# A change to a kernel

A Trainium2 kernel in raw Bass. Each change is traced through the code before it is run; then its result is given, and at the end why.

## The inputs

From the reference program:

~~~python
kernel_name = 'mk_gnn_ffn_d4_gnn_r8_32a928'
~~~

The reference program's inputs, by name, type and shape:

~~~text
x: float32 [256, 768]
src: int32 [4096]
dst: int32 [4096]
edge_type_3: int32 [4096]
L0_gnn_query_embs: float32 [8, 64, 768]
L0_gnn_W_rel1: float32 [3, 768, 768]
L0_gnn_W_root1: float32 [768, 768]
L0_gnn_b1: float32 [768]
L0_gnn_W_rel2: float32 [3, 768, 768]
L0_gnn_W_root2: float32 [768, 768]
L0_gnn_b2: float32 [768]
L0_gnn_Wg: float32 [768, 1536]
L0_gnn_bg: float32 [768]
L0_gnn_Wq: float32 [768, 1536]
L0_gnn_bq: float32 [768]
L0_ffn_g1: float32 [768]
L0_ffn_b1: float32 [768]
L0_ffn_g2: float32 [768]
L0_ffn_b2: float32 [768]
L0_ffn_Wr: float32 [768]
L0_ffn_br: float32 []
L0_ffn_Wq: float32 [768, 768]
L0_ffn_bq: float32 [768]
L0_ffn_Wk: float32 [768, 768]
L0_ffn_bk: float32 [768]
L0_ffn_Wv: float32 [768, 768]
L0_ffn_bv: float32 [768]
L0_ffn_Wo: float32 [768, 768]
L0_ffn_bo: float32 [768]
L0_ffn_Wm: float32 [768, 768]
L0_ffn_bm: float32 [768]
L0_ffn_W1: float32 [768, 384]
L0_ffn_bf1: float32 [384]
L0_ffn_W2: float32 [384, 768]
L0_ffn_bf2: float32 [768]
L1_gnn_W1: float32 [768, 1024]
L1_gnn_a_src1: float32 [4, 256]
L1_gnn_a_dst1: float32 [4, 256]
L1_gnn_b1: float32 [1024]
L1_gnn_g1: float32 [1024]
L1_gnn_be1: float32 [1024]
L1_gnn_Wr1: float32 [768, 1024]
L1_gnn_br1: float32 [1024]
L1_gnn_W2: float32 [1024, 768]
L1_gnn_a_src2: float32 [1, 768]
L1_gnn_a_dst2: float32 [1, 768]
L1_gnn_b2: float32 [768]
L1_gnn_g2: float32 [768]
L1_gnn_be2: float32 [768]
L1_gnn_Wr2: float32 [1024, 768]
L1_gnn_br2: float32 [768]
L1_ffn_Wr: float32 [8, 768]
L1_ffn_Wi: float32 [8, 384, 768]
L1_ffn_bi: float32 [8, 384]
L1_ffn_Wo: float32 [8, 768, 384]
L1_ffn_bo: float32 [8, 768]
L2_gnn_W1: float32 [1024, 768]
L2_gnn_att_src1: float32 [8, 128]
L2_gnn_att_dst1: float32 [8, 128]
L2_gnn_b1: float32 [1024]
L2_gnn_W2: float32 [768, 1024]
L2_gnn_att_src2: float32 [1, 768]
L2_gnn_att_dst2: float32 [1, 768]
L2_gnn_b2: float32 [768]
L2_ffn_gate_w: float32 [8, 768]
L2_ffn_gate_b: float32 [8]
L2_ffn_W1: float32 [8, 768, 768]
L2_ffn_B1: float32 [8, 768]
L2_ffn_W3: float32 [8, 768, 768]
L2_ffn_B3: float32 [8, 768]
L2_ffn_W2: float32 [8, 384, 768]
L2_ffn_B2: float32 [8, 768]
L2_ffn_Ws1: float32 [768, 768]
L2_ffn_Bs1: float32 [768]
L2_ffn_Ws3: float32 [768, 768]
L2_ffn_Bs3: float32 [768]
L2_ffn_Ws2: float32 [384, 768]
L2_ffn_Bs2: float32 [768]
L3_gnn_W: float32 [64, 64]
L3_gnn_attn_l: float32 [1, 12, 64]
L3_gnn_attn_r: float32 [1, 12, 64]
L3_gnn_W_res: float32 [64, 64]
L3_ffn_W_qkv: float32 [2304, 768]
L3_ffn_b_qkv: float32 [2304]
L3_ffn_W_gate: float32 [8, 768]
L3_ffn_b_gate: float32 [8]
L3_ffn_A: float32 [8, 16, 768]
L3_ffn_B_lora: float32 [8, 2304, 16]
L3_ffn_W_proj: float32 [768, 768]
L3_ffn_b_proj: float32 [768]
~~~

## The kernel

This version passes the check below. Parts that the changes do not touch are left out, as marked.

~~~python
from contextlib import ExitStack
import concourse.bass as bass
from concourse import mybir
P = 128
F32 = mybir.dt.float32
BF16 = mybir.dt.bfloat16
FR = mybir.dt.float32r
I32 = mybir.dt.int32
I16 = mybir.dt.int16
ALU = mybir.AluOpType
ACT = mybir.ActivationFunctionType
AX = mybir.AxisListType
N = 256
D = 768
# ... lines 15 to 87 left out
class Sem:
# ... lines 89 to 93 left out
    def also(self, *name):
        if name:
            assert self.point.get(name, self.count) == self.count, name
            self.point[name] = self.count
        return self.handle, self.step
# ... lines 99 to 104 left out
class Port:
# ... lines 106 to 109 left out
    def wait_ge(self, sem, *name):
        assert name or sem is self.own
        if isinstance(self.e, Tally):
            return
        value = sem.point[name] if name else sem.count
        if value > self.seen.get(id(sem), 0):
            self.e.wait_ge(sem.handle, value)
            self.seen[id(sem)] = value
def build(nc, dr, out, qgr):
    ctx = ExitStack()
    with ctx:
# ... lines 121 to 124 left out
        PS = ctx.enter_context(nc.psum_tensor("PS", [P, 4096], F32))
# ... lines 126 to 131 left out
        X = sb("X", 1536)
        XN = sb("XN", 1536)
# ... lines 134 to 142 left out
        with nc.sbuf_tensor("pad", [P, 8192], F32), nc.sbuf_tensor("AS", [P, 3072], FR) as AS, \
                nc.sbuf_tensor("XS", [P, 3072], FR) as XS, nc.sbuf_tensor("GS", [P, 3072], FR) as GS:
# ... lines 145 to 150 left out
        pe, act, vec, pool = newsem("pe_done"), newsem("act_done"), newsem("vec_done"), newsem("pool_done")
# ... lines 152 to 154 left out
        x_in, cols_in, edges_in, query_in, lora_in, stored = (newsem(n, 16) for n in (
# ... lines 156 to 159 left out
        sems = [pe, act, vec, pool, hi, lo, log, *landed, *rowin, x_in, cols_in, edges_in, query_in, lora_in, stored,
                pick_in, qg_out, *gin, *qin]
        T, A, V, G, L = Port(pe), Port(act), Port(vec), Port(pool), Port()
        x3 = X[:, :].rearrange("p (m f) -> p m f", m=2)
        xn3 = XN[:, :].rearrange("p (m f) -> p m f", m=2)
        XT = XTt[:, :].rearrange("p (k n) -> p k n", k=KT)
        AhT = AhTt[:, :].rearrange("p (r k n) -> p r k n", r=3, k=2)
        L3, L13 = (t[:, :].rearrange("p (m s) -> p m s", m=2) for t in (LOGS, LOGS1))
        ASv, XSv, GSv = (v[:, :].rearrange("p (a k n) -> p a k n", a=2, k=6) for v in (AS, XS, GS))
        HSv = HS[:, :].rearrange("p (a k n) -> p a k n", a=2, k=8)
        GH = [GS[:, 1536 * i:1536 * (i + 1)].rearrange("p (a k n) -> p a k n", a=2, k=3) for i in range(2)]
        def col(name, i=0, n=None):
            a, w = COLS[name]
            return cp[:, a + i:a + i + (w - i if n is None else n)]
# ... lines 174 to 177 left out
        def sm(name, n):
            if name not in smalls:
                at = sum(k for _, k in smalls.values())
                assert at + n <= 2560
                smalls[name] = (at, n)
            at, k = smalls[name]
            assert k == n, name
            return SM[:, at:at + n]
        def sm2(name, n):
            return sm(name, 2 * n).rearrange("p (m e) -> p m e", m=2)
# ... lines 188 to 199 left out
        turn = [0]
        def bank_at(i, name, *free):
            for sem, *point in held.get(i, ()):
                T.wait_ge(sem, *point)
            held[i] = free
            bank_of[name] = i
            return banks[i]
        def bank(name, *free):
            turn[0] += 1
            return bank_at((turn[0] - 1) % 8, name, *free)
        def ps(*name):
            return banks[bank_of[name]]
# ... lines 212 to 230 left out
        def feed_vec(upto):
            for i in range(V.fed, upto):
                if TILES[i].low == "V":
                    V.wait_ge(hi, "w", i)
                    V.e.tensor_tensor(w_lo(i), w_raw(i), w_hi(i), ALU.subtract).then_inc(*lo("w", i))
            V.fed = max(V.fed, upto)
        def feed_pool(upto):
            for i in range(G.fed, upto):
                if TILES[i].low == "G":
                    G.wait_ge(hi, "w", i)
                    G.e.tensor_tensor(w_lo(i), w_raw(i), w_hi(i), ALU.subtract).then_inc(*log("w", i))
            G.fed = max(G.fed, upto)
        def load_units(upto):
            for u in range(L.fed, len(UNITS)):
# ... lines 245 to 247 left out
                src = dr[name] if index is None else dr[name][index]
# ... lines 249 to 251 left out
                L.e.dma_start(raw[u % NRAW][:, 0:w], src[:, j * UNIT:j * UNIT + w]).then_inc(*landed[u % NRAW](u))
# ... lines 253 to 259 left out
        def load_row(name, width, free=None, parts=None):
            if free is not None:
                L.wait_ge(*free)
# ... lines 263 to 279 left out
        def tr(o, i):
            n = i.shape[0]
            return T.e.transpose(o, i, ident[0:n, 0:n])
# ... lines 283 to 288 left out
        def pe_gemm_T(name, t0, f0, f1, xs, free, before=None, more=None, at_=None):
# ... lines 290 to 302 left out
        def pe_gemm_N(name, t0, kt, nn, xs, free, before=None, more=None, wide=512, c0=0):
# ... lines 304 to 330 left out
        def pe_lin8(name, t0, us, free, before, at_, between=None):
            for u in us:
                bs = [bank_at(at_[u][m], (name, u, m), free(u, m)) for m in range(2)]
                for k in range(8):
# ... lines 335 to 341 left out
                    for m in range(2):
                        ms = slice(m * P, (m + 1) * P)
                        ins = mm(bs[m][:, 0:256], three_N(wh, wl, (HSv[:, 0, k, ms], HSv[:, 1, k, ms])), k == 0, k == 7)
                        if k == 7:
                            ins.then_inc(*pe(name, u, m))
                            if m and j == 2:
                                pe.also("w", i)
                        elif m and j == 2:
                            ins.then_inc(*pe("w", i))
        def pe_to_T(name, src, kt, before, free, at_=None):
            if at_ is None:
                bs = [bank((name, 2 * j), *free(2 * j)) for j in range(kt // 2)]
            else:
                bs = [bank_at(at_[j], (name, 2 * j), *free(2 * j)) for j in range(kt // 2)]
            for m in range(2):
                before(m)
                for k in range(kt):
                    h = (k % 2) * 256
                    ins = tr(bs[k // 2][:, h + m * P:h + (m + 1) * P], src[:, m, k * P:(k + 1) * P])
                    if m and k % 2:
                        ins.then_inc(*pe(name, k - 1))
        def warm(name, n):
            b = bank(("warm", name), (pe, "warm", name))
            T.wait_ge(cols_in, "cols")
# ... lines 366 to 368 left out
        def two(b):
            return b[:, :].rearrange("p (k n) -> p k n", k=2)
        def fetch(name, f):
            A.wait_ge(vec, "tiny")
            A.e.activation(sm("fetch" + name, 1), sm("tiny", 1), f).then_inc(*act())
# ... lines 374 to 377 left out
        def act_upper(h, src, *name):
            A.e.activation(h, src, ACT.Copy).then_inc(*act("upper", *name))
        def vec_lower(l, src, h, *name):
            V.wait_ge(act, "upper", *name)
            V.e.tensor_tensor(l, src, h, ALU.subtract).then_inc(*vec("lower", *name))
        def act_gemm(t0, n, evac=None, f0=0):
            for f in range(f0, n):
                feed_act(ahead(t0 + f))
                if evac is not None:
                    A.wait_ge(pe, "w", t0 + f)
                    evac(f)
        def vec_gemm(t0, n, evac=None, f0=0):
            for f in range(f0, n):
                feed_vec(ahead(t0 + f))
                if evac is not None:
                    V.wait_ge(pe, "w", t0 + f)
                    evac(f)
        def act_gemm_N(name, t0, kt, nn, evac=None):
            for j, c in enumerate(range(0, nn, 256)):
                feed_act(ahead(t0 + j * (2 if kt == 6 else 1)))
                if evac is not None and (c % 512 or c + 256 >= nn):
                    for m in range(2):
                        evac(name, m, c - c % 512, c + 256)
        def vec_gemm_N(name, t0, kt, nn, evac):
            for j, c in enumerate(range(0, nn, 256)):
                feed_vec(ahead(t0 + j * (2 if kt == 6 else 1)))
# ... lines 404 to 410 left out
        def vec_stats(name, src, F, before):
            half = F // 2
            for m in range(2):
                before(m)
                for c in range(2):
                    V.e.bn_stats(sm((name, "st", m), 12)[:, 6 * c:6 * c + 6],
                                 src[:, m, c * half:(c + 1) * half]).then_inc(*vec())
        def xstat(name, m, c0, c1):
            V.wait_ge(vec)
            for c in range(c0 // 256, c1 // 256):
                V.e.bn_stats(sm((name, "st", m), 18)[:, 6 * c:6 * c + 6], x3[:, m, 256 * c:256 * (c + 1)]).then_inc(*vec())
        def vec_moments(name, n):
            ag, rs = sm2((name, "ag"), 2), sm((name, "rs"), 2)
            V.wait_ge(vec)
            for m in range(2):
                V.e.bn_aggr(ag[:, m, :], sm((name, "st", m), n)).then_inc(*vec(name, "moments", m))
            V.wait_ge(act, name, "sqrt")
            V.e.reciprocal(rs, rs).then_inc(*vec())
            V.wait_ge(vec)
        def act_sqrt(name, then=None):
            fetch(name, ACT.Sqrt)
            A.wait_ge(vec, name, "moments", 1)
            A.wait_ge(cols_in, "cols")
            A.e.activation(sm((name, "rs"), 2), sm2((name, "ag"), 2)[:, :, 1], ACT.Sqrt,
                           bias=col("eps")).then_inc(*act(name, "sqrt"))
            if then is not None:
                fetch(name + "then", then)
        def vec_norm(name, src, dst, F):
            ag, rs = sm2((name, "ag"), 2), sm((name, "rs"), 2)
            for m in range(2):
                V.e.tensor_scalar(dst[:, m, 0:F], src[:, m, 0:F], ag[:, m, 0:1], rs[:, m:m + 1],
                                  ALU.subtract, ALU.mult).then_inc(*vec(name, m))
        def vec_ln(name, src, dst, F, stats=None):
            if stats is not None:
# ... lines 445 to 450 stand in the diff
        dcode = wk(16832, a=32)
        NB = 10
        oh = [wk(at, a=512).bitcast(BF16) for at in (*range(3072, 6144, 512), *range(14592, 16640, 512))]
        zero = AhTt[:, 0:128].bitcast(BF16)
        qT = wk(0, k=6, n=512)
        qh, ql = (v[:, :].rearrange("p (k n) -> p k n", k=6) for v in (AS, XS))
        qgf = wk(14336, m=4, f=768)
        qgs = QS[:, :].rearrange("p (a m f) -> p a m f", a=2, m=4)
        Cr = wk(6144, r=3, m=2, n=256)
        Cj = wk(6144, j=6, n=256)
        Cn = wk(7680, n=512)
        Cn3 = Cn.rearrange("p (m s) -> p m s", m=2)
        gq = FIRST["gq"]
        def adj_sync():
# ... lines 465 to 469 left out
            L.e.dma_start(x3, dr["x"].rearrange("(m p) f -> p m f", p=P)).then_inc(*x_in("x"))
            L.e.dma_start(XN[:, 0:1024], dr["pick"]).then_inc(*pick_in("pick"))
            L.e.dma_start(cp[:, :], dr["cols"]).then_inc(*cols_in("cols"))
# ... lines 473 to 480 left out
            qg_out.also("qg")
        def adj_pe():
            b = bank_at(7, ("wake",), (pe, "wake"))
# ... lines 484 to 487 left out
            acc = [bank_at(j, ("acc", j), (act, "Cr", j)) for j in range(6)]
# ... lines 489 to 496 left out
            def queries(c, i0):
                i = gq + c // 128
                bs = [bank_at(i0 + j, ("qg", c, j), (vec, "qgf", c, j)) for j in range(2)]
# ... lines 500 to 510 left out
                for j in (i, i + 1):
                    pe.also("w", j)
# ... lines 513 to 517 left out
            T.wait_ge(cols_in, "cols")
            for r in range(3):
                b = bank_at(2 + r, ("ah", r), (vec if r == 1 else act, "ah", r))
                for k in range(2):
                    for m in range(2):
                        ins = tr(b[:, k * 256 + m * P:k * 256 + (m + 1) * P], Cr[:, r, m, k * P:(k + 1) * P])
                ins.then_inc(*pe("ah", r))
            pe_to_T("xT0", xn3, KT, lambda m: T.wait_ge(vec, "ln0", m),
                    lambda k: [(act if k == 2 else vec, "xT0", k)], (5, 6, 7))
            queries(512, 0)
            turn[0] = 2
        def adj_act():
            feed_act(gq + 2)
            A.wait_ge(query_in, "queries")
            for k in range(6):
                act_upper(qh[:, k, :], qT[:, k, :], "q", k)
# ... lines 534 to 537 left out
            act_sqrt("ln0")
# ... lines 539 to 541 left out
            def queries(c):
                for j in range(2):
                    A.wait_ge(vec, "qgf", c, j)
                    act_upper(qgs[:, 0, 2 * j:2 * j + 2, c:c + 256], qgf[:, 2 * j:2 * j + 2, c:c + 256], "qg", c, j)
# ... lines 546 to 553 left out
        def adj_vec():
            V.e.memset(AhTt[:, 0:128], 0.0).then_inc(*vec("zero"))
            V.e.memset(sm("eps2", 1), 1e-10).then_inc(*vec())
            V.e.memset(sm("tiny", 1), 1.0).then_inc(*vec("tiny"))
# ... lines 558 to 560 left out
            V.e.scalar_tensor_tensor(out=dcode, in0=ef[:, 64:96], scalar=256.0, in1=ef[:, 32:64],
                                     op0=ALU.mult, op1=ALU.add).then_inc(*vec())
# ... lines 563 to 576 left out
            vec_ln("ln0", x3, xn3, D, lambda m: V.wait_ge(x_in, "x"))
# ... lines 578 to 588 left out
            V.e.reciprocal(cnt, cnt).then_inc(*vec())
            V.wait_ge(vec)
            V.e.tensor_tensor(Cj, Cj, cnt.unsqueeze(2).broadcast_to((P, 6, 256)), ALU.mult).then_inc(*vec("Cj"))
# ... lines 592 to 634 left out
        def rgcn_pe(n):
            def aggregate(r, f):
# ... lines 637 to 643 left out
                ins.then_inc(*pe("ag" + n, r, f))
# ... lines 645 to 665 left out
            products(t0 + 6, bs, False, False, as_at, lambda k: T.wait_ge(vec, "lower", "ag" + n, 0, k - k % 2))
            for f in range(0, 6, 2):
                aggregate(2, f)
            products(t0 + 12, bs, False, False, gs_at, lambda k: T.wait_ge(vec, "lower", "ag" + n, 1, k - k % 2))
            products(t0 + 18, bs, False, True, xs_at, lambda k: T.wait_ge(vec, "lower", "ag" + n, 2, k - k % 2))
# ... lines 671 to 675 left out
        def rgcn_act(n):
            t0 = FIRST["root" + n]
            def x_in_(k):
                src = XT if n == "1" else hT
# ... lines 680 to 685 left out
            def aggregate(r, f):
                A.wait_ge(pe, "ag" + n, r, f)
                if n == "1" and r == 1:
                    A.wait_ge(vec, "lower", "qg", 512, 1)
                act_upper(pair_of(AG_IN[r], 0, f), two(ps("ag" + n, r, f)), "ag" + n, r, f)
# ... lines 691 to 708 left out
            for f in range(6):
# ... lines 710 to 715 left out
                A.e.activation(hT[:, f, :], ps("hid" + n, f // 2)[:, (f % 2) * 256:(f % 2) * 256 + 256], ACT.Relu,
                               bias=col("g0b" + n, f, 1)).then_inc(*act("hid" + n, f))
# ... lines 718 to 720 left out
        def rgcn_vec(n):
            t0 = FIRST["root" + n]
            def x_in_(k):
                src = XT if n == "1" else hT
                vec_lower(pair_of(XSv, 1, k), src[:, k:k + 2, :], pair_of(XSv, 0, k), "x" + n, k)
            def aggregate(r, f):
                vec_lower(pair_of(AG_IN[r], 1, f), two(ps("ag" + n, r, f)), pair_of(AG_IN[r], 0, f), "ag" + n, r, f)
# ... lines 728 to 905 left out
        def gate_vec(n):
# ... lines 907 to 924 left out
            def weigh(p, q):
# ... lines 926 to 928 left out
                V.e.tensor_tensor(SG[p % NSG][:, q // 2, 0:1024], SP[q], GQ[p // 4 % 2][:, 0:1024],
                                  ALU.mult).then_inc(*vec("prod" + n, p, q))
# ... lines 931 to 957 left out
            for c in range(0, 6, 2):
                V.wait_ge(act, "tanh" + n, c)
                V.e.tensor_tensor(tq[:, c:c + 2, :], tq[:, c:c + 2, :], hT[:, c:c + 2, :],
                                  ALU.subtract).then_inc(*vec())
            for f in range(6):
# ... lines 963 to 972 left out
                V.e.tensor_tensor(tq[:, f, :], tq[:, f, :], aT[:, f, :], ALU.mult).then_inc(*vec())
# ... lines 974 to 980 left out
        def gate_pool(n):
            qq_ = FIRST["qq" + n]
            for p in range(NPR):
# ... lines 984 to 986 left out
                G.e.tensor_tensor(s, s, GQ[p // 4 % 2][:, 1024:1536].unsqueeze(1).broadcast_to((P, 2, 512)),
                                  ALU.mult).then_inc(*pool("prod" + n, p, 1))
# ... lines 989 to 1034 left out
        def logs_counts():
            G.wait_ge(vec, "Cn")
            G.wait_ge(pe, "ah", 2)
            G.wait_ge(cols_in, "cols")
            G.e.tensor_scalar(LOGS[:, :], Cn, 0.0, BIG, ALU.is_equal, ALU.mult).then_inc(*pool())
# ... lines 1040 to 1043 left out
            for m in range(2):
                G.e.tensor_tensor(LE3[:, m, :], L3[:, m, m * P:(m + 1) * P], off, ALU.mult).then_inc(*pool())
# ... lines 1046 to 1077 left out
        def pair_pe(a, qTv, kTv, vv, free):
# ... lines 1079 to 1087 left out
            def spread(i):
                b = bank_at(7, (n + "rb", i), (act, n + "rb", i))
                T.wait_ge(vec, n + "rs", i)
# ... lines 1091 to 1114 left out
        def pair_exp(a, i):
# ... lines 1116 to 1119 left out
            for h in range(2):
                bv = ps(n + "sc", i, h).rearrange("p (m n) -> p m n", m=2)
                for m in range(2):
                    A.e.activation(a.E[i % 2][:, h, m, :], bv[:, m, :], ACT.Exp, bias=a.least[i % 2][:, 2 * h + m:2 * h + m + 1],
                                   scale=-1.0, accum_out=a.rs[i % 2][:, m, h:h + 1]).then_inc(*act(n + "E", i, h, m))
# ... lines 1125 to 1151 left out
        def pair_vec(a, keep=None):
            n = a.name
            def ctx(i):
# ... lines 1155 to 1158 left out
                V.e.tensor_tensor(a.CT[i % 2], ps(n + "cx", i)[:, 0:256], a.RB[i % 2], ALU.mult).then_inc(*vec(n + "ctx", i))
            def lower(i):
                vec_lower(XSv[:, 1, i, :], a.CT[i % 2], XSv[:, 0, i, :], n + "ctx", i)
            for i in range(6):
                r = a.rs[i % 2]
                V.wait_ge(act, n + "E", i, 1, 1)
                V.e.reciprocal(r, r).then_inc(*vec())
                if keep is not None:
                    V.wait_ge(vec)
                    V.e.tensor_tensor(r, r, keep.broadcast_to((P, 2, 2)), ALU.mult).then_inc(*vec())
# ... lines 1169 to 1203 left out
        def l0ffn_pe():
# ... lines 1205 to 1209 left out
            mm(zb[:, 0:256], [(col("f0Wr", k, 1).broadcast_to((P, P)), nT[:, k, :]) for k in range(6)]).then_inc(*pe("z0"))
# ... lines 1211 to 1269 left out
            pe_to_T("nT1", xn3, KT, lambda m: T.wait_ge(vec, "f0c", m), lambda k: [(vec if k == 2 else act, "nT1", k)])
# ... lines 1271 to 1274 left out
        def affine_act(name, g, be, after=None):
# ... lines 1276 to 1289 left out
        def affine_vec(name, g, be, after=None):
# ... lines 1291 to 1299 left out
        def l0ffn_act():
# ... lines 1301 to 1305 left out
            A.e.activation(sm(("f0b", "rs"), 2), sm2(("f0a", "ag"), 2)[:, :, 1], ACT.Sqrt,
                           bias=sm("eps2", 1), scale=1.00001).then_inc(*act("f0b", "sqrt"))
            A.e.activation(sm(("f0a", "rs"), 2), sm2(("f0a", "ag"), 2)[:, :, 1], ACT.Sqrt,
                           bias=col("eps")).then_inc(*act("f0a", "sqrt"))
# ... lines 1310 to 1314 left out
            act_gemm(fq, 6, lambda f: A.e.activation(f0qA[:, f, :], ps("f0q", f)[:, 0:256], ACT.Identity,
                                                     bias=sm("f0bq8", 6)[:, f:f + 1], scale=-0.125).then_inc(*act("f0q", f)))
            act_gemm(fk, 6, lambda f: A.e.activation(f0kA[:, f, :], ps("f0k", f)[:, 0:256], ACT.Identity,
                                                     bias=col("f0bk", f, 1)).then_inc(*act("f0k", f)))
# ... lines 1319 to 1338 left out
        def l0ffn_vec():
            feed_vec(fq + NPAIR - 1)
            ag, once, twice = sm2(("f0a", "ag"), 2), sm(("f0a", "rs"), 2), sm(("f0b", "rs"), 2)
# ... lines 1342 to 1452 left out
            G.e.tensor_tensor(GSv[:, 1, :, :], mixT, GSv[:, 0, :, :], ALU.subtract).then_inc(*pool("lower", "mix"))
# ... lines 1454 to 1470 left out
        def gat_pe(g, row_of, xl_there, at=nothing):
            n, H, C = g.name, g.H, g.C
# ... lines 1473 to 1511 left out
        def gat_act(g, at=nothing):
            n, H = g.name, g.H
# ... lines 1514 to 1548 left out
        def weights_sums(g, m, h0, h1):
            dv = g.den[:, m, h0:h1]
            V.wait_ge(act, g.name + "exp", h1 - 1)
            V.e.tensor_scalar(dv, dv, 1e-16, None, ALU.add).then_inc(*vec())
            V.wait_ge(vec)
            V.e.reciprocal(dv, dv).then_inc(*vec())
        def gat_vec(g, evac, at=nothing):
            n, H, C = g.name, g.H, g.C
# ... lines 1557 to 1653 left out
        def one_leave(g, m, evac):
# ... lines 1655 to 1658 left out
            V.e.reciprocal(g.den[:, m, :], g.den[:, m, :]).then_inc(*vec())
# ... lines 1660 to 1664 left out
        def scale_add(dst, src, C, before):
            def f(m, h0, h1, c0, c1, p, den):
                before()
                for h in range(h0, h1):
                    a = h * C + c0
                    o = (h - h0) * C
                    V.e.scalar_tensor_tensor(out=dst[:, m, a:a + c1 - c0], in0=p[:, o:o + c1 - c0],
                                             scalar=den[:, h:h + 1], in1=src(m, slice(a, a + c1 - c0)),
                                             op0=ALU.mult, op1=ALU.add).then_inc(*vec())
            return f
        def xs_pe(name):
            pe_to_T(name + "T", xn3, KT, lambda m: T.wait_ge(vec, name, m), lambda k: [(vec, "lower", name, k)])
        def xs_act(name):
            for k in range(0, 6, 2):
                A.wait_ge(pe, name + "T", k)
                act_upper(pair_of(XSv, 0, k), two(ps(name + "T", k)), name, k)
        def xs_vec(name):
            for k in range(0, 6, 2):
                V.wait_ge(pe, name + "T", k)
                vec_lower(pair_of(XSv, 1, k), two(ps(name + "T", k)), pair_of(XSv, 0, k), name, k)
        def xt_pool(name):
            for k in range(0, 6, 2):
                G.wait_ge(vec, "lower", name, k)
                G.e.tensor_tensor(XT[:, k:k + 2, :], pair_of(XSv, 0, k), pair_of(XSv, 1, k), ALU.add).then_inc(*pool(name + "T", k))
# ... lines 1689 to 1713 left out
        def l1gnn_pe():
# ... lines 1715 to 1726 left out
            pe_to_T("h1T", g1o, 8, lambda m: T.wait_ge(vec, "g1ln", m), lambda k: [(act, "h1", k)], (0, 1, 2, 3))
# ... lines 1728 to 1778 left out
        def l1gnn_act():
# ... lines 1780 to 1783 left out
            def skip(f0, f1):
                act_gemm(wr1, f1, lambda f: A.e.activation(
                    rT[:, f, :], ps("g1r", f)[:, 0:256], ACT.Identity, bias=col("g1br1", f, 1)).then_inc(*act("g1r", f)), f0)
# ... lines 1787 to 1794 left out
            for k in range(0, 8, 2):
                A.wait_ge(pe, "h1T", k)
                for i in range(2):
                    A.e.activation(h1T[:, k + i, :], two(ps("h1T", k))[:, i, :], ACT.Relu, bias=col("g1be1", k + i, 1),
                                   scale=col("g1g1", k + i, 1)).then_inc(*act())
# ... lines 1800 to 1810 left out
        def l1gnn_vec():
# ... lines 1812 to 1820 left out
            def add_stat(m, h0, h1, c0, c1, p, den):
                add(m, h0, h1, c0, c1, p, den)
                V.wait_ge(vec)
                V.e.bn_stats(sm(("g1ln", "st", m), 12)[:, 3 * h0:3 * h0 + 6],
                             g1o[:, m, h0 * 256:h1 * 256]).then_inc(*vec())
# ... lines 1826 to 1829 left out
            for k in range(0, 8, 2):
                V.wait_ge(act, "h1", k)
# ... lines 1832 to 1859 left out
            ag, rr = sm2(("g1l2", "ag"), 2), sm(("g1l2", "rs"), 2)
            V.wait_ge(*row_sem("g1g2"))
            for m in range(2):
                V.e.scalar_tensor_tensor(out=g1o2[:, m, :], in0=g1o2[:, m, :], scalar=ag[:, m, 0:1],
                                         in1=row("g1g2")[:, 0:768], op0=ALU.subtract, op1=ALU.mult).then_inc(*vec("g1g2", m))
            V.wait_ge(vec)
            for m in range(2):
                V.e.scalar_tensor_tensor(out=x3[:, m, :], in0=g1o2[:, m, :], scalar=rr[:, m:m + 1], in1=x3[:, m, :],
                                         op0=ALU.mult, op1=ALU.add).then_inc(*vec("g1x", m))
# ... lines 1869 to 1874 left out
        def l1gnn_pool():
            for n in ("g1br2", "g1be2"):
                G.wait_ge(*row_sem(n))
                for m in range(2):
# ... lines 1879 to 1881 left out
                    G.e.tensor_tensor(x3[:, m, :], x3[:, m, :], row(n)[:, 0:768], ALU.add).then_inc(*pool(n, m))
# ... lines 1883 to 1892 left out
        def top2_rank(name, val, n, m):
# ... lines 1894 to 1901 left out
            V.e.tensor_tensor(q[:, m, :, :], q[:, m, :, :], lt8[:, 0:n, 0:n], ALU.mult).then_inc(*vec())
# ... lines 1903 to 1917 left out
        def vec_less8(name, z):
# ... lines 1919 to 1922 left out
            V.e.tensor_tensor(z, z, mx.unsqueeze(2).broadcast_to((P, 2, 8)), ALU.subtract).then_inc(*vec(name + "less"))
# ... lines 1924 to 1929 left out
        def vec_norm8(name, z):
# ... lines 1931 to 1934 left out
            V.e.reciprocal(s, s).then_inc(*vec())
            V.wait_ge(vec)
            V.e.tensor_tensor(z, z, s.unsqueeze(2).broadcast_to((P, 2, 8)), ALU.mult).then_inc(*vec())
# ... lines 1938 to 1992 left out
        def l1ffn_act():
            act_sqrt("f1a", ACT.Gelu)
            xs_act("f1a")
            for e in range(8):
                def gelu(k):
                    if e:
                        A.wait_ge(vec, "lower", "gelu", e - 1, k)
                    A.e.activation(gtmp[:, k, :], ps(("f1u", e), k)[:, 0:256], ACT.Gelu,
                                   bias=col("f1bi", e * 3 + k, 1)).then_inc(*act("gelu", e, k))
# ... lines 2002 to 2011 left out
        def l1ffn_vec():
            vec_ln("f1a", x3, xn3, D)
            xs_vec("f1a")
            def down(e):
                def out_(name, m, c0, c1):
# ... lines 2017 to 2020 left out
                    V.e.scalar_tensor_tensor(out=xv, in0=n_out(name, c0, c1, m), scalar=lg[:, m, e:e + 1], in1=xv,
                                             op0=ALU.mult, op1=ALU.add).then_inc(*vec("f1d", e, c0, m))
# ... lines 2023 to 2025 left out
            def route(part_):
# ... lines 2027 to 2034 left out
                else:
                    V.wait_ge(act, "f1exp")
                    V.e.tensor_tensor(lg, lg, sm2("f1sel", 8), ALU.mult).then_inc(*vec())
# ... lines 2038 to 2101 left out
        def l2gnn_act():
# ... lines 2103 to 2110 left out
            for k in range(0, 8, 2):
                A.wait_ge(pe, "h2T", k)
                A.e.activation(HSv[:, 0, k:k + 2, :], two(ps("h2T", k)), ACT.Relu).then_inc(*act("h2", k))
# ... lines 2114 to 2116 left out
        def l2gnn_vec():
# ... lines 2118 to 2120 left out
            def h2_lower(k):
                V.wait_ge(pe, "h2T", k)
                V.wait_ge(act, "h2", k)
                V.e.scalar_tensor_tensor(out=HSv[:, 1, k:k + 2, :], in0=two(ps("h2T", k)), scalar=0.0,
                                         in1=HSv[:, 0, k:k + 2, :], op0=ALU.max, op1=ALU.subtract).then_inc(*vec("lower", "h2", k))
# ... lines 2126 to 2133 left out
            for u in range(3):
# ... lines 2135 to 2137 left out
                if u == 1:
                    V.wait_ge(*row_sem("g2b2"))
                    V.e.tensor_tensor(x3, x3, bcast2("g2b2"), ALU.add).then_inc(*vec("g2x"))
            one_vec(gat2b)
            add = scale_add(x3, lambda m, c: x3[:, m, c], 768, lambda: V.wait_ge(vec, "g2x"))
# ... lines 2143 to 2177 left out
        def l2ffn_act():
            act_sqrt("f2a")
            xs_act("f2a")
            for e in range(9):
                i = e % 2
                def first(f):
# ... lines 2184 to 2186 left out
                    A.e.activation(hb[i][:, f, :], ps(("f2a", e), f)[:, 0:256], ACT.Identity,
                                   bias=b1).then_inc(*act("f2h", e, f))
# ... lines 2189 to 2207 left out
        def l2ffn_vec():
            vec_ln("f2a", x3, xn3, D)
            xs_vec("f2a")
            def down(e):
                def out_(name, m, c0, c1):
# ... lines 2213 to 2216 left out
                    if e < 8:
                        V.e.scalar_tensor_tensor(out=xv, in0=n_out(name, c0, c1, m), scalar=comb9[:, m, e:e + 1], in1=xv,
                                                 op0=ALU.mult, op1=ALU.add).then_inc(*vec("f2d", e, c0, m))
# ... lines 2220 to 2224 left out
            def route(f):
                if f == 0:
                    V.wait_ge(act, "f2exp")
                    vec_norm8("f2", sc8)
                    V.e.tensor_tensor(sg, sc8, col("f2gb").unsqueeze(1).broadcast_to((P, 2, 8)), ALU.add).then_inc(*vec())
# ... lines 2230 to 2235 left out
                elif f == 3:
                    keep = top2_pick("f2grp", 4)
                    V.e.tensor_scalar(keep, keep, 1.0, -BIG, ALU.subtract, ALU.mult).then_inc(*vec())
# ... lines 2239 to 2245 left out
                else:
# ... lines 2247 to 2249 left out
                    V.e.tensor_tensor(comb9[:, :, 0:8], sc8, sel, ALU.mult).then_inc(*vec("f2comb"))
            for e in range(9):
# ... lines 2252 to 2264 left out
                def second(f):
                    b3 = col("f2Bs3", f, 1) if e == 8 else col("f2B3", e * 6 + f, 1)
                    V.wait_ge(act, "f2h", e, f)
                    V.e.scalar_tensor_tensor(out=hb[i][:, f, :], in0=ps(("f2b", e), f)[:, 0:256], scalar=b3,
                                             in1=hb[i][:, f, :], op0=ALU.add, op1=ALU.mult).then_inc(*vec("f2h3", e, f))
# ... lines 2270 to 2276 left out
                def gated(ks, k):
# ... lines 2278 to 2280 left out
                    V.e.scalar_tensor_tensor(out=hl[:, ks, :], in0=hl[:, ks, :], scalar=1.0, in1=hg[:, ks, :],
                                             op0=ALU.add, op1=ALU.mult).then_inc(*vec())
                    V.wait_ge(vec)
                    V.wait_ge(act, "f2sig", e)
                    V.e.tensor_tensor(hl[:, ks, :], hl[:, ks, :], sgb[i][:, ks, :], ALU.mult).then_inc(*vec("f2g", e, k))
                vec_gemm(f2("b", e), 6, second)
                if e < 8:
# ... lines 2288 to 2290 left out
                    vec_lower(GH[i][:, 1, :, :], hl, GH[i][:, 0, :, :], "f2g", e, 2)
                    for k in range(2):
                        vec.also("lower", "f2g", e, k)
                else:
                    for k in range(3):
                        vec_lower(GH[0][:, 1, k, :], hl[:, k, :], GH[0][:, 0, k, :], "f2g", 8, k)
# ... lines 2297 to 2302 left out
        res = wk(1536, m=2, f=768)
        BD = col("g3BD")
        g3o = wk(3072, m=2, f=768)
        gat3 = Gat("g3_", 12, 64, ft, 4608, L3, (4, 5, 6, 7))
        VB = sm("g3VB", 24)
# ... lines 2308 to 2311 left out
        def l3gnn_pe():
            b = bank(("VB",), (act, "VB"))
            mm(b[:, 0:24], [(col("g3WD"), col("g3al"))]).then_inc(*pe("VB"))
            warm("g3a", WARM[4])
            pe_to_T("g3T", xn3, KT, lambda m: T.wait_ge(vec, "g3a", m), lambda k: [(act if k == 2 else vec, "g3T", k)],
# ... lines 2317 to 2320 left out
            b = bank_at(3, ("g3_ad",), (vec, "g3_dots"))
# ... lines 2322 to 2327 left out
            def features(i):
                if i == 0:
                    for m in range(2):
                        for k in range(6):
                            if k % 2 == 0:
                                b = bank_at(2 + 3 * m + k // 2, ("ft", m, k), (act, "ft", m, k), (vec, "res", m, k))
# ... lines 2334 to 2336 left out
            gat_pe(gat3, row_of, lambda: T.wait_ge(act, "ft", 1, 4), features)
            turn[0] = 0
        def ft_part(m, k):
            pv = ps("ft", m, k).rearrange("p (k a n) -> p k a n", k=2, a=2)
            c0 = k * P
            return ([v[:, m, c0:c0 + 256].rearrange("p (k n) -> p k n", k=2) for v in (ft, res)],
                    [pv[:, :, a, :] for a in range(2)])
        def l3gnn_act():
            A.wait_ge(pe, "VB")
            act_copy(VB, ps("VB")[:, 0:24], "VB")
            act_sqrt("g3a")
            A.wait_ge(pe, "g3T", 2)
            act_copy(XT[:, 2:4, :], two(ps("g3T", 2)), "g3T", 2)
            fetch("g3exp", ACT.Exp)
# ... lines 2351 to 2353 left out
                        for k in range(0, 6, 2):
                            A.wait_ge(pe, "ft", m, k)
                            A.wait_ge(vec, "f2d", 8, 512, 1)
                            to, of = ft_part(m, k)
                            act_copy(to[0], of[0], "ft", m, k)
            gat_act(gat3, features)
        def l3gnn_vec():
            vec_ln("g3a", x3, xn3, D)
            for k in (0, 4):
                V.wait_ge(pe, "g3T", k)
                vec_copy(XT[:, k:k + 2, :], two(ps("g3T", k)), "g3T", k)
# ... lines 2365 to 2371 stand in the diff
                            V.wait_ge(act, "ft", m, k)
                            to, of = ft_part(m, k)
                            vec_copy(to[1], of[1], "res", m, k)
            def out_(m, h0, h1, c0, c1, p, den):
                n = h1 - h0
# ... lines 2377 to 2390 stand in the diff
        f3qA, f3kA = wk(512, k=6, n=256), wk(2048, k=6, n=256)
        f3vA = wk(3584, m=2, f=768)
        att3 = Pairs("f3", [wk(5120, n=1024), wk(6144, n=1024)], [wk(7168, n=1024), wk(8192, n=1024)],
                     [wk(9216 + 256 * i, n=256) for i in range(2)], [wk(9728 + 256 * i, n=256) for i in range(2)])
        pr = sm2("f3pr", 8)
        def l3ffn_sync():
            load_units(zq + 15)
            load_row("f3bv", 768, (vec, "g2b_rows"))
            load_units(zq + 24)
            load_row("f3bp", 768, (vec, "g2x"))
            L.wait_ge(vec, "y", 0, 1)
            L.wait_ge(vec, "y", 512, 1)
            L.e.dma_start(out.rearrange("(m p) f -> p m f", p=P), x3).then_inc(*stored("out"))
# ... lines 2404 to 2410 stand in the diff
                T.wait_ge(lo, "w", zq + f)
                if f == 0:
                    T.wait_ge(vec, "lower", "f3a", 4)
                wh, wl = w_hi(zq + f), w_lo(zq + f)
                for k in range(6):
                    ks = slice(k * P, (k + 1) * P)
                    ins = mm(o, three_T(wh[:, ks], wl[:, ks], xs_at(k)), k == 0 and f % 2 == 0, False, True)
                ins.then_inc(*pe("w", zq + f))
            q_base(0)
            q_base(1)
            logits_pe("f3z", "f3gw", "f3a")
            T.wait_ge(lora_in, "lora")
            for m in range(2):
                b = bank(("ad", m), (vec, "ad", m))
# ... lines 2425 to 2428 left out
            b = bank(("adT",), (vec, "adT"))
            for m in range(2):
                T.wait_ge(vec, "ad", m)
                ins = tr(b[:, m * P:(m + 1) * P], ad[:, m, :])
# ... lines 2433 to 2438 left out
            pe_gemm_T("f3k", zk, 0, 6, xs_at, lambda f: (act, "f3k", f), None,
                      lambda f: [(LB[:, 768 + f * P:768 + (f + 1) * P], adT)], (4, 5, 6, 7))
            def there(i):
                T.wait_ge(act, "f3q", i)
                T.wait_ge(act, "f3k", i)
            for i in range(2):
                pair_scores(att3, i, f3qA, f3kA, there)
            turn[0] = 4
            pe_gemm_N("f3v", zv, 6, 768, xs_at, lambda c, m: (vec, "f3v", c, m), None,
                      lambda m, c0, c1: [(adT[:, m * P:(m + 1) * P], LB[:, 1536 + c0:1536 + c1])])
            T.wait_ge(vec, "f3v", 512, 1)
            pair_pe(att3, f3qA, f3kA, f3vA, there)
# ... lines 2451 to 2460 stand in the diff
            A.wait_ge(pe, "f3q")
            A.wait_ge(vec, "f3bq8")
            for f in range(6):
                A.e.activation(f3qA[:, f, :], ps("f3q", f // 2)[:, (f % 2) * 256:(f % 2) * 256 + 256], ACT.Identity,
                               bias=sm("f3bq8", 6)[:, f:f + 1], scale=-0.125).then_inc(*act("f3q", f))
            act_gemm(zk, 6, lambda f: A.e.activation(f3kA[:, f, :], ps("f3k", f)[:, 0:256], ACT.Identity,
                                                     bias=col("f3bk", f, 1)).then_inc(*act("f3k", f)))
            fetch("f3exp", ACT.Exp)
            for i in range(2):
                feed_act(ahead(zv + 2 * i))
                pair_exp(att3, i)
            feed_act(ahead(zv + 4))
# ... lines 2473 to 2481 stand in the diff
                              ALU.add).then_inc(*vec("f3zraw"))
            vec_softmax8("f3", pr)
            vec_norm8("f3", pr)
            sel = vec_top2("f3", pr, 8)
            V.e.tensor_tensor(pr, pr, sel, ALU.mult).then_inc(*vec())
            V.wait_ge(vec)
            V.e.tensor_scalar(pr, pr, 2.0, None, ALU.mult).then_inc(*vec())
            V.wait_ge(vec)
            for m in range(2):
                V.wait_ge(pe, "ad", m)
                V.e.tensor_tensor(ad[:, m, :].rearrange("p (n r) -> p n r", n=8),
                                  ps("ad", m)[:, 0:P].rearrange("p (n r) -> p n r", n=8),
                                  pr[:, m, :].unsqueeze(2).broadcast_to((P, 8, 16)), ALU.mult).then_inc(*vec("ad", m))
            vec_gemm(zq, 6, None, 2)
            V.wait_ge(pe, "adT")
            vec_copy(adT, ps("adT")[:, 0:256], "adT")
            V.e.tensor_scalar(sm("f3bq8", 6), col("f3bq"), -0.125, None, ALU.mult).then_inc(*vec("f3bq8"))
            vec_gemm(zk, 6)
            V.wait_ge(*row_sem("f3bp"))
            V.e.tensor_tensor(x3, x3, bcast2("f3bp"), ALU.add).then_inc(*vec("f3x"))
# ... lines 2502 to 2507 left out
            feed_vec(ahead(zv))
            pair_least(att3, 0)
            pair_least(att3, 1)
            feed_vec(ahead(zv + 2))
            v_out(0, 512)
            feed_vec(ahead(zv + 4))
            v_out(512, 768)
            pair_vec(att3)
            def y_out(name, m, c0, c1):
                V.wait_ge(pe, name, c1 - 256, m)
                V.wait_ge(vec, "f3x")
                V.e.tensor_tensor(x3[:, m, c0:c1], x3[:, m, c0:c1], n_out(name, c0, c1, m), ALU.add).then_inc(*vec("y", c0, m))
            vec_gemm_N("f3y", zp, 6, 768, y_out)
        def l3ffn_pool():
            xt_pool("f3a")
# ... lines 2523 to 2533 left out
        def tensor_program(e):
            T.start(e)
            held.clear()
            turn[0] = 0
# ... lines 2538 to 2596 left out
def _lay(i):
# ... lines 2598 to 2609 left out
    def two(a, b, n):
        a, b = (v.reshape(P, -1, n * TILE) for v in (a, b))
        return np.stack([a, b], 2).reshape(P, -1)
# ... lines 2613 to 2702 left out
def kernel(**inputs):
# ... lines 2704 to 2707 left out
    dr = {k: nc.dram_tensor(k + "_in", v.shape, mybir.dt.from_np(v.dtype), kind="ExternalInput").ap()
# ... lines 2709 to 2714 left out
~~~

## The check

Each version is built for the chip and then run in the instruction-level simulator with its race detector on. The run must end, and the outputs must be finite and agree with the reference within bounds. A version can fail by a data race, a semaphore race, a deadlock, NaN or inf, wrong values, a read of memory that it has not written, or a refusal by the build. The simulator fills memory that was never written with NaN and refuses most reads of bytes that still belong to an earlier tile.

## Change 1, to the kernel above

~~~diff
--- before.py
+++ after.py
@@ -445,6 +445,44 @@
                 vec_stats(name, src, F, stats)
             vec_moments(name, 12 if stats is not None else 18)
             vec_norm(name, src, dst, F)
+        def half_ln(name, m, n=18):
+            V.wait_ge(vec)
+            V.e.bn_aggr(sm2((name, "ag"), 2)[:, m, :], sm((name, "st", m), n)).then_inc(*vec(name, "moments", m))
+        def half_sqrt(name, m):
+            A.wait_ge(vec, name, "moments", m)
+            A.wait_ge(cols_in, "cols")
+            A.e.activation(sm((name, "rs"), 2)[:, m:m + 1], sm2((name, "ag"), 2)[:, m, 1:2], ACT.Sqrt,
+                           bias=col("eps")).then_inc(*act(name, "sqrt", m))
+        def half_norm(name, m, src):
+            ag, rs = sm2((name, "ag"), 2), sm((name, "rs"), 2)
+            V.wait_ge(act, name, "sqrt", m)
+            V.e.reciprocal(rs[:, m:m + 1], rs[:, m:m + 1]).then_inc(*vec())
+            V.wait_ge(vec)
+            for i, (c0, c1) in enumerate(((0, 256), (256, D))):
+                V.e.tensor_scalar(xn3[:, m, c0:c1], src[:, m, c0:c1], ag[:, m, 0:1], rs[:, m:m + 1],
+                                  ALU.subtract, ALU.mult).then_inc(*vec(name, m, i))
+        def half_turn(name, m, at_=None):
+            for k in range(6):
+                if m == 0 and k % 2 == 0:
+                    free = (vec, "lower", name, k)
+                    bank((name + "T", k), free) if at_ is None else bank_at(at_[k // 2], (name + "T", k), free)
+                if k in (0, 2):
+                    T.wait_ge(vec, name, m, k // 2)
+                h = (k % 2) * 256
+                ins = tr(ps(name + "T", k - k % 2)[:, h + m * P:h + (m + 1) * P], xn3[:, m, k * P:(k + 1) * P])
+                if k % 2:
+                    ins.then_inc(*pe(name + "T", m, k - 1))
+        def half_of_bank(name, m, k):
+            return two(ps(name + "T", k))[:, :, m * P:(m + 1) * P]
+        def half_upper(name, m, k):
+            A.wait_ge(pe, name + "T", m, k)
+            act_upper(XSv[:, 0, k:k + 2, m * P:(m + 1) * P], half_of_bank(name, m, k), name, m, k)
+        def half_lower(name, m, k):
+            V.wait_ge(pe, name + "T", m, k)
+            vec_lower(XSv[:, 1, k:k + 2, m * P:(m + 1) * P], half_of_bank(name, m, k),
+                      XSv[:, 0, k:k + 2, m * P:(m + 1) * P], name, m, k)
+            if m:
+                vec.also("lower", name, k)
         ei = wk(16640, a=96).bitcast(I32)
         io16 = wk(16896, a=384).bitcast(I16)
         ef = wk(16736, a=96)
@@ -2365,7 +2403,17 @@
             V.wait_ge(pe, "g3_ad")
             V.e.tensor_scalar(gat3.ad, ps("g3_ad")[:, 0:24].rearrange("p (m h) -> p m h", m=2), 0.8, None,
                               ALU.mult).then_inc(*vec("g3_dots"))
+            def close(m, c0, c1):
+                V.wait_ge(vec)
+                V.e.tensor_tensor(g3o[:, m, c0:c1], g3o[:, m, c0:c1], res[:, m, c0:c1], ALU.add).then_inc(*vec())
+                V.wait_ge(vec)
+                V.e.scalar_tensor_tensor(out=x3[:, m, c0:c1], in0=g3o[:, m, c0:c1], scalar=0.0, in1=x3[:, m, c0:c1],
+                                         op0=ALU.max, op1=ALU.add).then_inc(*vec())
+                xstat("f3a", m, c0, c1)
             def residual(i):
+                if i == gat3.H + 1:
+                    for m in range(2):
+                        close(m, 0, 512)
                 if i == 1:
                     for m in range(2):
                         for k in range(0, 6, 2):
@@ -2377,14 +2425,10 @@
                 V.e.tensor_tensor(g3o[:, m, h0 * 64:h1 * 64].rearrange("p (h c) -> p h c", h=n),
                                   p.rearrange("p (h c) -> p h c", h=n),
                                   den[:, h0:h1].unsqueeze(2).broadcast_to((P, n, 64)), ALU.mult).then_inc(*vec())
+                if h1 == gat3.H:
+                    close(m, 512, 768)
+                    half_ln("f3a", m)
             gat_vec(gat3, out_, residual)
-            V.wait_ge(vec)
-            V.e.tensor_tensor(g3o, g3o, res, ALU.add).then_inc(*vec())
-            V.wait_ge(vec)
-            for m in range(2):
-                V.e.scalar_tensor_tensor(out=x3[:, m, :], in0=g3o[:, m, :], scalar=0.0, in1=x3[:, m, :],
-                                         op0=ALU.max, op1=ALU.add).then_inc(*vec("g3x", m))
-                xstat("f3a", m, 0, 768)
         zq, zk, zv, zp = (FIRST["f3" + n] for n in "qkvp")
         ad = wk(0, m=2, f=128)
         adT = wk(256, n=256)
@@ -2404,7 +2448,8 @@
             L.wait_ge(stored, "out")
         def l3ffn_pe():
             warm("f3a", WARM[4])
-            xs_pe("f3a")
+            for m in range(2):
+                half_turn("f3a", m)
             bs = [bank(("f3q", j), (act, "f3q", 2 * j + 1)) for j in range(3)]
             def q_base(f):
                 o = bs[f // 2][:, (f % 2) * 256:(f % 2) * 256 + 256]
@@ -2451,10 +2496,13 @@
             turn[0] = 0
             pe_gemm_N("f3y", zp, 6, 768, xs_at, lambda c, m: (vec, "y", c, m), lambda k: T.wait_ge(vec, "lower", "f3ctx", k))
         def l3ffn_act():
-            A.wait_ge(vec, "g3x", 1)
             feed_act(zq + NPAIR - 1)
-            act_sqrt("f3a")
-            xs_act("f3a")
+            fetch("f3a", ACT.Sqrt)
+            for m in range(2):
+                half_sqrt("f3a", m)
+            for m in range(2):
+                for k in range(0, 6, 2):
+                    half_upper("f3a", m, k)
             act_gemm(zq, 2)
             act_softmax8("f3", pr)
             act_gemm(zq, 6, None, 2)
@@ -2473,9 +2521,13 @@
             pair_act(att3, none)
             act_gemm_N("f3y", zp, 6, 768)
         def l3ffn_vec():
+            feed_vec(zq + 1)
+            for m in range(2):
+                half_norm("f3a", m, x3)
+            for m in range(2):
+                for k in range(0, 6, 2):
+                    half_lower("f3a", m, k)
             feed_vec(zq + NPAIR - 1)
-            vec_ln("f3a", x3, xn3, D)
-            xs_vec("f3a")
             vec_gemm(zq, 2)
             V.wait_ge(pe, "f3z")
             V.e.tensor_tensor(pr, logits("f3z"), col("f3gb").unsqueeze(1).broadcast_to((P, 2, 8)),
~~~

### Trace

1. The hunks in order.
- Hunk 1 adds per-half helpers: `half_ln`, `half_sqrt`, `half_norm`, `half_turn`, `half_of_bank`, `half_upper`, `half_lower`. They touch the smalls `ag`, `rs`, `st` of "f3a", `xn3`, three PSUM banks named ("f3aT", k), `XSv`, and semaphores `pe`, `act`, `vec`.
- Hunk 2 adds `close(m, c0, c1)` on `g3o`, `res`, `x3`, and calls it for columns 0:512 at `residual(gat3.H + 1)`.
- Hunk 3 calls `close(m, 512, 768)` and `half_ln` inside `out_` when `h1 == gat3.H`. It removes the whole-width tail and the point ("g3x", m).
- Hunk 4 replaces `xs_pe("f3a")` with `half_turn` for m = 0, 1.
- Hunk 5 drops `A.wait_ge(vec, "g3x", 1)` and uses `half_sqrt` and `half_upper`.
- Hunk 6 uses `half_norm` and `half_lower`, and splits the feed into `feed_vec(zq + 1)` before and `feed_vec(zq + NPAIR - 1)` after.

2. Banks in `half_turn`. For m = 0 and k = 0, 2, 4, `bank(...)` takes three banks in turn, as `pe_to_T` did with `kt // 2` = 3, so `turn` advances by the same count. Each bank's free point is (vec, "lower", "f3a", k). Call the banks B0, B2, B4. With `h = (k % 2) * 256`, the transposes write `h + m * P` onward:
- m = 0: k = 0 writes B0[0:128], k = 1 writes B0[256:384]; k = 2, 3 do the same in B2; k = 4, 5 in B4.
- m = 1: k = 0 writes B0[128:256], k = 1 writes B0[384:512]; likewise B2 and B4.
Both halves share each bank, on all 128 partitions, in disjoint columns.

3. PE increments. `if k % 2: ins.then_inc(*pe(name + "T", m, k - 1))` fires for both m. So ("f3aT", 0, 0) is posted after only the m = 0 writes to B0. In the old `pe_to_T` the condition was `if m and k % 2`, so a reader of a bank started only after both halves were written.

4. Readers of B0. `half_upper("f3a", 0, 0)` waits `A.wait_ge(pe, "f3aT", 0, 0)` and then ScalarE reads `two(B0)[:, :, 0:128]`. `half_lower("f3a", 0, 0)` waits on the same point and on (act, "upper", "f3a", 0, 0), then VectorE reads the same bytes.

5. Is the m = 1 write to B0 ordered against those reads? For m = 1 the `bank` call is skipped, since it sits under `if m == 0 and k % 2 == 0`. The only PE waits are `T.wait_ge(vec, name, m, k // 2)` at k = 0 and k = 2, that is (vec, "f3a", 1, 0) and (vec, "f3a", 1, 1), posted by `half_norm("f3a", 1, x3)`. What these points carry:
- `half_norm` m = 1 waits on (act, "f3a", "sqrt", 1).
- In `l3ffn_act` both `half_sqrt` calls come before every `half_upper`, so that point says nothing about the ScalarE reads of B0.
- In `l3ffn_vec` both `half_norm` calls come before every `half_lower`, so the VectorE reads come later than the point PE waits on.
In the other direction, `half_upper` (0, 0) waits only for ("f3aT", 0, 0), which precedes the m = 1 transposes. No chain joins the PE write of B0[128:256] to the ScalarE read of B0[0:128], or to the VectorE read of it. The Trainium skill, "PSUM — Partial Sum Buffer", states that two engines on one bank and quadrant collide even at disjoint columns, and that the guard must be by bank and quadrant, not by address. The pair is unordered on every schedule: a PSUM bank conflict. B2 and B4 have the same pair.

6. More pairs in the same banks. ScalarE runs upper (0,0), (0,2), (0,4), (1,0), (1,2), (1,4) waiting only on `pe`. `half_upper` (1, 0) reads B0 with no wait on (vec, "lower", "f3a", 0, 0), while `half_lower` (0, 0) reads B0 on VectorE. The same page counts a ScalarE read against a VectorE read as a collision. In the old code each bank had one ScalarE read followed by one VectorE read, joined by `V.wait_ge(act, "upper", *name)`. This is a second unordered pair, later than the first.

7. `xn3` column waits. Piece i = 0 covers 0:256, which is k = 0, 1; piece i = 1 covers 256:768, which is k = 2 to 5. The waits at k = 0 (index 0) and k = 2 (index 1) match those ranges.

8. Points other code uses. `q_base` waits (vec, "lower", "f3a", 4) and `xt_pool` waits (vec, "lower", name, k). `vec.also("lower", name, k)` under `if m` sets these at the count of lower (1, k), which follows lower (0, k) on VectorE. Bank reuse waits on the same points, and lower (1, k) itself waited on upper (1, k). These names all resolve. The old points (pe, "f3aT", k) and ("g3x", m) vanish; no printed line still waits on them, and the left-out lines cannot be checked.

9. Statistics. `xstat("f3a", m, 0, 512)` fills `st` slices 0:6 and 6:12; `xstat("f3a", m, 512, 768)` fills 12:18. `half_ln` does `V.wait_ge(vec)` and aggregates 18 values. `half_sqrt` waits (vec, name, "moments", m) and writes `rs[:, m:m + 1]`. `half_norm` waits the sqrt point, takes the reciprocal, then `V.wait_ge(vec)` precedes the use of `rs` and `ag` as pointer scalars. All operands are SBUF fp32 on VectorE or ScalarE, and the sizes 18, 4 and 2 match the earlier `sm` sizes.

10. `close(m, 0, 512)` reads `g3o` columns 0:512, heads 0 to 7 at 64 columns each. Whether `residual` is called with i = 13, and whether `out_` has written heads 0 to 7 for both m by then, lies in `gat_vec`, whose lines are left out. Inside `close`, each step is preceded by `V.wait_ge(vec)`, which also covers the `res` copies made at i = 1.

11. The removed `A.wait_ge(vec, "g3x", 1)` held back `feed_act(zq + NPAIR - 1)`. The body of `feed_act` and the buffers it writes are left out, so this cannot be settled. If `w_hi` slots overlap data of the l3gnn stage, it would show as an earlier race of the same class.

12. Deadlock. Chain: moments (m), sqrt (m), norm (m), transposes (m), upper, lower. VectorE's `feed_vec(zq + 1)` needs `hi` for tile zq, which ScalarE feeds at the top of `l3ffn_act` before any sqrt. ScalarE's uppers need PE, which needs the norms, which need the sqrts issued earlier. The printed lines form no cycle; waits inside `feed_act` are left out.

13. Weighing. The arithmetic, point names and build appear sound on the printed lines. The fault of step 5 is structural: PE's m = 1 transposes write B0, B2 and B4 while ScalarE and VectorE read the m = 0 halves of those banks with no ordering wait. Step 6 adds a later pair of the same kind. Steps 10 and 11 rest on unseen lines. The forecast is a data race, a PSUM bank conflict first met on B0 between the m = 1, k = 0 transpose and `half_upper("f3a", 0, 0)`.

Verdict before the run: it fails with a data race (chance of passing: 14 in 100).

### Result

The version failed with a data race.

~~~text
PsumBankConflict: PSUM bank conflict (core 0): PE WRITE(PS) and the earlier Activation READ(PS) both use PSUM bank 1, partitions 0-31, and nothing orders them: the earlier instruction is Activation instruction #1055 and engine PE is only synchronized with Activation instructions through #1054.
Prior Instruction I-2507 : ACT Activation wait:S[pe_done]>=998 out=[dt.float32r@XS_set:[[3072, 128], [256, 2], [1, 128]]] in=[dt.float32@PS_set+512:[[4096, 128], [256, 2], [1, 128]], 0, 1, 0] func=ActivationFunctionType.Copy  update:S[act_done]++1
Current Instruction I-15692 :  PE Matmult wait:S[vec_done]>=1142 out=[dt.float32@PS_set+640:[[4096, 128], [1, 128]]] in=[dt.float32@cp_set+800:[[1823, 128], [1, 128]], dt.float32@XN_set+768:[[1536, 128], [1, 128]]] start_tensor_calc=True stop_tensor_calc=True is_transpose=True tile_size=(128, 128) tile_position=(0, 0) 
~~~

## Trying a fix

Steps 5 and 6 found it. `PS_set+512` is bank 1 (B0 after the warm bank), read by Activation #1055, `half_upper("f3a", 0, 0)`; `PS_set+640` is the m = 1, k = 0 transpose. PE's `vec_done` wait of 1142 covers only the norm. The second half must wait for `half_lower` of the first, per bank.

~~~diff
--- before.py
+++ after.py
@@ -469,4 +469,6 @@
                 if k in (0, 2):
                     T.wait_ge(vec, name, m, k // 2)
+                if m and k % 2 == 0:
+                    T.wait_ge(vec, "lower", name, 0, k)
                 h = (k % 2) * 256
                 ins = tr(ps(name + "T", k - k % 2)[:, h + m * P:h + (m + 1) * P], xn3[:, m, k * P:(k + 1) * P])
~~~

`half_lower` (0, k) follows `half_upper` (0, k) through its `act` wait, so one wait orders the PE write after both reads, and m = 1 readers follow that write; step 6's pair closes too. No cycle appears: VectorE issues both norms before the first lower, and the lowers of m = 0 need only m = 0 transposes. The count of banks and increments is unchanged. The remaining risk is a hidden fault in the left-out `gat_vec` order or in the feeds. Chance of passing: 85 in 100.

The patched version passed the check.

The run confirms that the wait orders the reported pair and that no other fault shows; the patched version was not run on a chip. It cures the fault, once per shared bank. It gives up an overlap: PE no longer turns half m = 1 right after its norm, but in each bank after `half_lower` of half m = 0. The `close` and feed hunks passed only together, so neither is proven alone.

## Why change 1 failed

The rule is in the message and in the Trainium skill, "PSUM — Partial Sum Buffer": two engines on one bank and quadrant need ordering even at disjoint columns. The old `pe_to_T` shared its banks between the halves too, but `if m and k % 2` held every reader until both halves were written. By that page a chip would raise `PSUM_COLLISION` and could read wrong data if the accesses overlap (not run).

The trace in hindsight. Steps 3 and 5 decided it, and they hold. Step 6's second pair is not shown by the run; the patched version closes it as well, since `half_upper` (1, k) waits for a transpose that itself waited for `half_lower` (0, k). Steps 8, 10, 11 and 12 rested in part on left-out lines. The patched version keeps `close`, the dropped `A.wait_ge(vec, "g3x", 1)` and `feed_vec(zq + 1)`, so those doubts are settled for the check, not for the chip.

To carry over. When a change posts a PE completion point per half so readers can start early, check whether the other half's later PE writes land in the same PSUM bank and quadrant as those reads, and if they do, that a wait orders them after the reads; disjoint columns are not enough.
